# A change to a kernel

A Trainium2 kernel in raw Bass. Each change is traced through the code before it is run; then its result is given, and at the end why.

## The inputs

From the reference program:

~~~python
kernel_name = 'mk_rec_standalone_d1_rec_r8_16b425'
_drawn_inputs = setup_inputs
def setup_inputs(seed: int=0):
    np.random.seed(seed)
    _w = jnp.asarray
    def _rec_inputs():
        import jax
        import jax.numpy as jnp
        _rk = jax.random.key(seed)
        r_input = jax.random.randint(jax.random.fold_in(_rk, 1), (512, 200), 78, 199964, jnp.int32)
        return r_input
    r_input = _rec_inputs()
    def _L0_rec_setup():
        import jax, jax.numpy as jnp
        import numpy as np
        NTOKEN = 25000
        NINP = 64
        def gcn_conv(x, W, b, row, col, num_nodes):
            h = x @ W
            loop = jnp.arange(num_nodes, dtype=row.dtype)
            row_sl = jnp.concatenate([row, loop])
            col_sl = jnp.concatenate([col, loop])
            deg = jax.ops.segment_sum(jnp.ones_like(col_sl, dtype=h.dtype), col_sl, num_segments=num_nodes)
            dinv = jax.lax.rsqrt(jnp.maximum(deg, 1.0))
            norm = dinv[row_sl] * dinv[col_sl]
            msg = h[row_sl] * norm[:, None]
            out = jax.ops.segment_sum(msg, col_sl, num_segments=num_nodes)
            return out + b
        key = jax.random.key(seed)
        k1, k2, k3, k4, k5, k6, k7 = jax.random.split(key, 7)
        B, L, E = (64, 200, 250000)
        inp = jax.random.randint(k1, (B, L), 0, NTOKEN, dtype=jnp.int64 if jax.config.jax_enable_x64 else jnp.int32)
        input_timestamp = jax.random.randint(k2, (B, L), 0, 37500)
        input_id = jax.random.randint(k3, (B,), 0, NTOKEN)
        edge_index = jax.random.randint(k4, (2, E), 0, NTOKEN)
        emb = jax.random.normal(k5, (NTOKEN, NINP), dtype=jnp.float32) * np.sqrt(2.0 / (NTOKEN + NINP))
        emb = emb.at[0].set(0.0)
        W1 = jax.random.normal(k6, (NINP, 2 * NINP), dtype=jnp.float32) * np.sqrt(2.0 / (3 * NINP))
        b1 = jnp.zeros((2 * NINP,), dtype=jnp.float32)
        W2 = jax.random.normal(k7, (2 * NINP, NINP), dtype=jnp.float32) * np.sqrt(2.0 / (3 * NINP))
        b2 = jnp.zeros((NINP,), dtype=jnp.float32)
        return {'input': inp, 'input_timestamp': input_timestamp, 'input_id': input_id, 'edge_index': edge_index, 'emb': emb, 'W1': W1, 'b1': b1, 'W2': W2, 'b2': b2}
    _L0_rec_all = _L0_rec_setup()
    _L0_rec_in = {k: v for k, v in _L0_rec_all.items() if k in ('input_timestamp', 'input_id', 'edge_index', 'emb', 'W1', 'b1', 'W2', 'b2')}
    del _L0_rec_all
    return {'r_input': r_input, 'L0_rec_input_timestamp': _L0_rec_in['input_timestamp'], 'L0_rec_input_id': _L0_rec_in['input_id'], 'L0_rec_edge_index': _L0_rec_in['edge_index'], 'L0_rec_emb': _L0_rec_in['emb'], 'L0_rec_W1': _L0_rec_in['W1'], 'L0_rec_b1': _L0_rec_in['b1'], 'L0_rec_W2': _L0_rec_in['W2'], 'L0_rec_b2': _L0_rec_in['b2']}
def setup_inputs(seed=0):
    import zlib
    import numpy as np
    out = dict(_drawn_inputs(seed))
    spreads = {'L0_rec_b1': (0.0, 0.1), 'L0_rec_b2': (0.0, 0.1)}
    factors = {'L0_rec_emb': 8.0, 'L0_rec_W1': 8.0}
    for name, (base, spread) in spreads.items():
        noise = np.random.default_rng([zlib.crc32(name.encode()), seed]).standard_normal(out[name].shape)
        drawn = base * np.exp(spread * noise) if base else spread * noise
        out[name] = jnp.asarray(drawn.astype(out[name].dtype))
    for name, factor in factors.items():
        out[name] = (out[name] * factor).astype(out[name].dtype)
    return out
~~~

## The kernel

This version passes the check below. Parts that the changes do not touch are left out, as marked.

~~~python
from contextlib import ExitStack
import concourse.bass as bass
from concourse import mybir
F32 = mybir.dt.float32
BF16 = mybir.dt.bfloat16
F16 = mybir.dt.float16
I32 = mybir.dt.int32
U8 = mybir.dt.uint8
U16 = mybir.dt.uint16
ALU = mybir.AluOpType
ACT = mybir.ActivationFunctionType
AX = mybir.AxisListType
P = 128
NODES, FEAT, HID, EDGES = 25000, 64, 128, 250000
LOOKUPS = 512 * 200
NT = -(-NODES // P)
BT = 2
NB = NT // BT
BN = BT * P
ET = 4
EN = ET * P
VP = 4
RW = 512
EP = 125
EC = EDGES // EP
W8 = 8
SORTED = (24, 32, 32, 32, 40, 40, 50)
CHUNKS = len(SORTED)
SORT0 = [sum(SORTED[:c]) for c in range(CHUNKS)]
BATCHED = sum(SORTED)
TILES = [-(-n * W8 * EP // P) for n in SORTED]
GBS = [-(-t // W8) for t in TILES]
GB0 = [sum(GBS[:c]) for c in range(CHUNKS)]
GATHERS = sum(GBS)
VBS = [-(-(t + NB - 1) // W8) for t in TILES]
VB0 = [sum(VBS[:c]) for c in range(CHUNKS)]
BATCHES = sum(VBS)
GT = max(TILES)
WIDTH = [n * W8 for n in VBS]
CV = max(WIDTH)
LAG = (W8 - 1 + NB - 1) // W8
RINGB = 16
RINGT = RINGB * W8
RECIPROCAL = (1 << 18) // RINGT + 1
SLOTS = NB * W8
RANKS = SLOTS // 2
CODE = 4096
HALF = CODE // 2
NIBBLE = 16
SPLIT = 112
OUT_TILES = LOOKUPS // P
OUT_GROUP = 20
OUT_GROUPS = OUT_TILES // OUT_GROUP
OUT_SLOTS = 8
GROUPS = NT // ET
HALF8 = W8 // 2
CREDIT = 2
VISIT_CREDIT = 2 * W8 // 4
ADD_CREDIT = 2 * W8
TRING = 8
RING = 2 * W8
LATE_ADDS = (4, 5, 6, 7)
BEHIND = W8 + len(LATE_ADDS)
FIRST_ALONE = 6
VISITS_AFTER = (0, 4, 8, 10, 8, 8, 12)
ALONE = sum(SORTED[1:]) - FIRST_ALONE + sum(VISITS_AFTER)
UNIT = 4
UNITS = -(-NB // UNIT)
SPAN = 8
FEW = SPAN - 1
SCALED = 14
ON_ACT = (2, 5, 7)
ON_DVE = W8 - len(ON_ACT)
LOW = 2 * P
HIGH = NT // 2
HROW = LOW + 1 + W8
HBUF = 4
HISTW = HBUF * W8 * (HROW + 1) // 2
BY_SIGN = 3
BY_ONEHOT = W8 - BY_SIGN
SHARE = 4
SIGNS = SPAN * BY_SIGN - 1
NOWHERE = 600.0
MARK = 1 << 16
assert NT % ET == 0 and CV <= RW and BATCHED * W8 == EC and GROUPS % 2 and NB == HIGH and BN == LOW and NT % SCALED == 0
assert all(n % SPAN == 0 for n in SORTED[:-1]) and all(n % 2 == 0 for n in SORTED + VISITS_AFTER) and FIRST_ALONE % 2 == 0
assert ALONE <= VB0[CHUNKS - 1] and ALONE + GROUPS <= BATCHES and NB // 2 % 2 and UNITS * SPAN <= SORT0[CHUNKS - 1]
assert OUT_GROUPS * OUT_GROUP == OUT_TILES and OUT_SLOTS * OUT_GROUP <= NT and TRING == W8 and SHARE == HALF8
assert P * NT // NIBBLE + 1 <= HALF and NIBBLE * LOW == CODE and RANKS <= 512 and W8 % SHARE == 0 and HBUF * HIGH <= 2 * NT
assert all(t * RECIPROCAL >> 18 == t // RINGT for t in range(GATHERS * W8)) and GATHERS * W8 * RECIPROCAL < 1 << 23
assert HISTW <= RINGT * FEAT and RINGT <= P and GATHERS * P < 1 << 15
assert CV * P < MARK and MARK // P % RW == 0 and CV <= P * VP and SLOTS + (VP + 4) * NB <= 4 * CV
def dve_rank(k):
    return k - sum(m < k for m in ON_ACT)
def chunk_of(n):
    return max(c for c in range(CHUNKS) if GB0[c] <= n)
def real_tiles(n):
    c = chunk_of(n)
    return min(W8, TILES[c] - (n - GB0[c]) * W8)
def span_parts(c):
    first, end = SORT0[c] // SPAN, (SORT0[c] + SORTED[c]) // SPAN
    cuts = [first] + [x for x in (UNITS - 1, UNITS) if first < x < end] + [end]
    return list(zip(cuts, cuts[1:]))
def unit_block(u):
    return min(u * (UNIT // BT), NB // 2 - UNIT // BT)
def build(nc, r_input, edge_index, embT, W1T, b1, W2, b2, out):
    with ExitStack() as ctx:
        def sb(name, shape, dt):
            return ctx.enter_context(nc.sbuf_tensor(name, shape, dt))
        def sem(name):
            return ctx.enter_context(nc.semaphore(name))
        table = [nc.dram_tensor(f"table{r}", [P * NT, FEAT], F32).ap() for r in range(2)]
        lookup = nc.dram_tensor("lookup", [P * NT + P, FEAT], F32).ap()
        visits_dram = nc.dram_tensor("visits_dram", [2, CHUNKS, P * VP], I32).ap()
        counts_dram = nc.dram_tensor("counts_dram", [CHUNKS, SLOTS], U16).ap()
        acc = sb("acc", [P, NT, FEAT], F32)
        RINGW = RINGT * FEAT
        scratch = sb("scratch", [P, RINGW + 3 * EC], I32)
        rows, cols = (acc[:, a:a + 32, :].bitcast(I32).rearrange("p t f -> p (t f)")[:, 0:EC] for a in (32, 64))
        row_base = acc[:, 96:128, :].bitcast(I32).rearrange("p t f -> p (t f)")[:, 0:EC]
        low_byte, high_byte = (cols.bitcast(U8).rearrange("p (e b) -> p e b", b=4)[:, :, b] for b in range(2))
        digit_i = [scratch[:, RINGW + k * EC:RINGW + (k + 1) * EC] for k in range(2)]
        digit = [d.bitcast(F32) for d in digit_i]
        edge_hi = scratch[:, RINGW + 2 * EC:RINGW + 3 * EC].bitcast(F16)
        ramp = sb("ramp", [P, RW], F16)
        order = sb("order", [P, BN], F16)
        zeros = sb("zeros", [P, 512], F16)
        ones = sb("ones", [P, P], F16)
        before = sb("before", [P, P], BF16)
        after = sb("after", [P, P], BF16)
        itself = sb("itself", [P, P], BF16)
        hi_onehot = sb("hi_onehot", [P, 2, W8, NT], F16)
        lo_rows = scratch[:, 0:HISTW].bitcast(F16).rearrange("p (b j n) -> p b j n", b=HBUF, j=W8)
        hi_rows = hi_onehot[:, :, :, :].rearrange("p b j n -> p (b j n)")[:, 0:HBUF * W8 * HIGH].rearrange("p (b j n) -> p b j n", b=HBUF, j=W8)
        lo_onehot = sb("lo_onehot", [P, 2, W8, P], F16)
        late = sb("late", [P, TRING * CV + 2 * W8 * P + 2 * RING * BN], F16)
        edge_lo = late[:, 0:2 * EC]
        lo_half = late[:, 2 * EC:4 * EC].bitcast(F32)
        emb_sb = late[:, 4 * EC:4 * EC + 4 * UNIT * P // BT].bitcast(F32)
        b1_sb = sb("b1_sb", [HID, 1], F32)
        b2_rep = sb("b2_rep", [P, FEAT], F32)
        w12 = sb("w12", [P, 2 * FEAT], F32)
        c_rep = sb("c_rep", [P, FEAT], F32)
        deg = sb("deg", [P, NT], F32)
        dinv = sb("dinv", [P, NT], F32)
        dtmp = sb("dtmp", [P, NT], F32)
        seed = sb("seed", [P, CHUNKS, SLOTS], U16)
        dec_all = sb("dec", [P, 4 * CV], F32)
        dec = [dec_all[:, k * CV:(k + 1) * CV] for k in range(2)]
        dec_i = [dec_all[:, k * CV:(k + 1) * CV].bitcast(I32) for k in range(2, 4)]
        running = dec_all[:, 0:SLOTS]
        ended = dec_all[:, SLOTS:SLOTS + VP * NB].rearrange("p (k n) -> p k n", k=VP)
        tot, endt = (dec_all[:, SLOTS + (VP + k) * NB:SLOTS + (VP + k + 1) * NB] for k in range(2))
        tot_i, low = (dec_all[:, SLOTS + (VP + k) * NB:SLOTS + (VP + k + 1) * NB].bitcast(I32) for k in range(2, 4))
        visit_no_i = sb("visit_no_i", [P, VP], I32)
        visit_no = sb("visit_no", [P, VP], F32)
        blk_f = sb("blk_f", [P, VP], F32)
        tile_of = sb("tile_of", [P, CHUNKS, VP], F32)
        tile_of_ring = sb("tile_of_ring", [P, VP], F32)
        tile_i = sb("tile_i", [P, VP], I32)
        visit_at = sb("visit_at", [P, 2, CHUNKS * VP], I32)
        ends_batch = sb("ends_batch", [P, 1], F32)
        ends = sb("ends", [P, NB], I32)
        visits = sb("visits", [2, BATCHES * W8], I32)
        blk_onehot = sb("blk_onehot", [P, W8, NB], BF16)
        place_i = sb("place_i", [P, 2, W8], I32)
        prt16 = sb("prt16", [P, W8, 2], F16)
        tcol = sb("tcol", [P, 2, W8], I32)
        prt_onehot = sb("prt_onehot", [P, 2, W8, P], F16)
        at = [0, TRING * CV, TRING * CV + 2 * W8 * P, TRING * CV + 2 * W8 * P + 2 * RING * BN]
        tcol_onehot = late[:, at[0]:at[1]].rearrange("p (r t) -> p r t", r=TRING)
        piece = late[:, at[1]:at[2]].rearrange("p (k j m) -> p k j m", k=2, j=W8)
        source = sb("source", [P, GATHERS * W8], I32)
        target = sb("target", [P, BATCHES * W8], F32)
        w1_sb, w2_sb, b1_rep = (lo_onehot[:, 0, :, :].rearrange("p j m -> p (j m)").bitcast(F32)[:, a:b]
                                for a, b in ((0, 2 * FEAT), (2 * FEAT, 3 * FEAT), (3 * FEAT, 3 * FEAT + P)))
        visit_source = lo_onehot[:, 0, :, :].rearrange("p j m -> p (j m)")[:, 0:2 * CV].bitcast(F32)
        turned = lo_onehot[:, 1, :, :].rearrange("p j m -> p (j m)").bitcast(F32)
        visit_tile = hi_onehot[:, :, :, :].rearrange("p b j n -> p (b j n)")[:, 0:2 * VP * GT].bitcast(F32).rearrange(
            "p (k t) -> p k t", k=VP)
        identity = sb("identity", [P, P], F32)
        target_onehot = late[:, at[2]:at[3]].bitcast(F32).rearrange("p (r n) -> p r n", r=RING)
        distance = sb("distance", [P, 2 * LOW], F16)
        by_group = distance[0:HIGH, :].bitcast(F32)
        sign_half = sb("sign_half", [HIGH, LOW + 1], F32)[:, :]
        summed = sb("summed", [HIGH, 2, CHUNKS, W8], F32)
        counted = sb("counted", [HIGH, CHUNKS, W8], U16)
        zero_col = sb("zero_col", [P, 1], F32)
        one_col = sb("one_col", [P, 1], F32)
        gath = scratch[:, 0:RINGW].bitcast(F32).rearrange("p (k f) -> p k f", k=RINGT)
        ramp_i = target[:, 0:RW].bitcast(I32)
        order_i = target[:, RW:RW + BN].bitcast(I32)
        ask_i = scratch[:, RINGW:RINGW + OUT_TILES]
        spare_row = sb("spare_row", [P, 1], F32)
        ask_f = late[:, 2 * OUT_TILES:4 * OUT_TILES].bitcast(F32)
        out_rows = acc[:, 0:OUT_SLOTS * OUT_GROUP, :].rearrange("p (h k) f -> p h k f", h=OUT_SLOTS)
        ps = ctx.enter_context(nc.psum_tensor("ps", [P, 8, 512], F32))
        rank_ps = ps[:, 0:2, 0:RANKS]
        place_ps = [[ps[:, 2 + k, 0:w] for k in range(2)] for w in WIDTH]
        visit_ps = [ps[:, 4 + k // SHARE, k % SHARE * BT * FEAT:(k % SHARE + 1) * BT * FEAT] for k in range(RING)]
        deg_ps = ps[:, 6, 0:NT]
        onehot_ps, sign_ps = (ps[0:HIGH, k, 0:HROW] for k in (6, 7))
        emb_ps = ps[:, 4, :]
        w_ps = ps[:, 4, :]
        tiles_ps = ps[:, 2, 0:GT]
        turned_ps = ps[0:CV // VP, 3, :]
        cols_loaded = sem("cols_loaded")
        rows_loaded = sem("rows_loaded")
        weights_loaded = sem("weights_loaded")
        ask_loaded = sem("ask_loaded")
        emb_loaded = sem("emb_loaded")
        ints_made = sem("ints_made")
        triangles_made = sem("triangles_made")
        ramps_cast = sem("ramps_cast")
        b1_spread = sem("b1_spread")
        w12_done = sem("w12_done")
        w12_copied = sem("w12_copied")
        emb_multiplied = sem("emb_multiplied")
        emb_copied = sem("emb_copied")
        table_scaled = sem("table_scaled")
        edge_step = sem("edge_step")
        edge_cast = sem("edge_cast")
        halves_made = sem("halves_made")
        hist_onehots = sem("hist_onehots")
        counters_set = sem("counters_set")
        sign_rows = sem("sign_rows")
        sign_copied = sem("sign_copied")
        group_step = sem("group_step")
        turned_degrees = sem("turned_degrees")
        counts_made = sem("counts_made")
        counts_stored = sem("counts_stored")
        counts_spread = sem("counts_spread")
        hist_added = sem("hist_added")
        chunk_counted = sem("chunk_counted")
        counts_copied = sem("counts_copied")
        deg_copied = sem("deg_copied")
        deg_step = sem("deg_step")
        constant_added = sem("constant_added")
        root_taken = sem("root_taken")
        base_step = sem("base_step")
        mark_step = sem("mark_step")
        identity_made = sem("identity_made")
        visits_stored = sem("visits_stored")
        visits_loaded = sem("visits_loaded")
        visit_tiles = sem("visit_tiles")
        turned_made = sem("turned_made")
        turned_copied = sem("turned_copied")
        tiles_made = sem("tiles_made")
        sources_ready = sem("sources_ready")
        rank_zeroed = sem("rank_zeroed")
        rank_seeded = sem("rank_seeded")
        blk_onehots = sem("blk_onehots")
        rank_summed = sem("rank_summed")
        rank_advanced = sem("rank_advanced")
        rank_step = sem("rank_step")
        pieces_ready = sem("pieces_ready")
        tcol_onehots = sem("tcol_onehots")
        columns_placed = sem("columns_placed")
        decode_step = sem("decode_step")
        target_onehots = sem("target_onehots")
        act_onehots = sem("act_onehots")
        distances = sem("distances")
        gathered = [[sem(f"gathered_{which}_{r}") for which in ("even", "odd")] for r in range(2)]
        landed_of = [sem(f"landed_of_{r}") for r in range(2)]
        waits_passed = sem("waits_passed")
# ... lines 266 to 275 left out
        RANK = 6
        DEC = 7
        table_v = [t.rearrange("(g p h) f -> p g h f", p=P, h=BT) for t in table]
        lookup_v = lookup[0:P * NT, :].rearrange("(g p h) f -> p g h f", p=P, h=BT)
        ROUND_TILES = [[sum(real_tiles(m) for m in range(b, n + 1, 2)) for n in range(b, GATHERS, 2)] for b in range(2)]
        def landed(r, n):
            return gathered[r][n % 2], 16 * ROUND_TILES[n % 2][n // 2]
        block = ctx.enter_context(nc.Block())
        @block.sync
        def _(sp):
# ... lines 286 to 295 left out
            def spread_counts(a, b):
                sp.dma_start(counts_dram[a:b, :].rearrange("c (n j) -> n c j", j=W8), counted[:, a:b, :]).then_inc(counts_stored, 16)
                sp.wait_ge(counts_stored, 16 if a == 0 else 2 * 16)
                sp.dma_start(seed[:, a:b, :], counts_dram[a:b, :].rearrange("(a c) k -> a c k", a=1).broadcast_to(
                    [P, b - a, SLOTS])).then_inc(counts_spread, 16)
            for u in range(UNITS):
                if u > 0:
                    sp.wait_ge(emb_multiplied, u)
                for h in range(2):
                    first = (unit_block(u) + h * (NB // 2)) * BN
                    sp.dma_start(emb_sb[h * FEAT:(h + 1) * FEAT, :], embT[:, first:first + UNIT * P]).then_inc(emb_loaded, 16)
                if u == COUNTS_SPAN:
                    sp.wait_ge(counts_made, 1)
                    spread_counts(0, 1)
# ... lines 310 to 321 left out
            def count_landings(r):
                for n in range(GATHERS):
                    sp.wait_ge(*landed(r, n))
                    sp.sem_inc(landed_of[r], P)
# ... lines 326 to 361 left out
                def gather(place, t, batch):
                    pool.indirect_dma_start(
                        out=place, out_offset=None, in_=table[r],
                        in_offset=bass.IndirectOffsetOnAxis(ap=source[:, t:t + 1], axis=0)).then_inc(batch, 16)
# ... lines 366 to 394 left out
        def _(act):
# ... lines 396 to 414 left out
            def sign_batch(s, b, first=BY_ONEHOT):
                act.wait_ge(hist_added, s + 1)
                for j in range(first, W8):
                    act.activation(lo_rows[0:EP, b, j, 0:LOW + 1], ramp[0:EP, 0:LOW + 1], ACT.Sign,
                                   bias=lo_half[0:EP, bass.ds(s * W8 + j, 1)], scale=-1.0).then_inc(sign_rows, 1)
            def sign_span(i):
                for k in range(SPAN):
                    sign_batch(i * SPAN + k, k % HBUF, first=BY_ONEHOT + (k == FEW))
            def copy_unit(u, n):
                act.wait_ge(emb_multiplied, u + 1)
                act.copy(acc[:, :, :].rearrange("p (s t) f -> p s t f", s=2)[:, :, bass.ds(n, UNIT), :],
                         emb_ps.rearrange("p (q s f) -> p s q f", s=2, f=FEAT)).then_inc(emb_copied, 1)
            def copy_counts(c):
                act.wait_ge(hist_added, SORT0[c] + SORTED[c] + HBUF)
                act.copy(summed[:, 0, c, :], onehot_ps[:, LOW + 1:HROW]).then_inc(counts_copied, 1)
                act.copy(summed[:, 1, c, :], sign_ps[:, LOW + 1:HROW]).then_inc(counts_copied, 1)
            for c in range(CHUNKS):
                for a, b in span_parts(c):
# ... lines 433 to 436 left out
                    if a == UNITS - 1:
                        copy_unit(a, unit_block(a) * BT)
                for s in range((SORT0[c] + SORTED[c]) // SPAN * SPAN, SORT0[c] + SORTED[c]):
                    sign_batch(s, s % HBUF)
                copy_counts(c)
            act.activation(sign_half, sign_ps[:, 0:LOW + 1], ACT.Copy, scale=0.5).then_inc(sign_copied, 1)
            def scale_column(s, j, b):
                if j % HALF8 == 0:
                    act.wait_ge(columns_placed, s * 2 + (j // HALF8 + 1))
                for k in range(2):
                    made = act.activation(piece[0:EP, k, j, :], prt_onehot[0:EP, b, j, :], ACT.Copy,
                                          scale=digit[k][0:EP, bass.ds(s * W8 + j, 1)])
                made.then_inc(pieces_ready, 1)
            def act_onehot(g, k, odd):
                n = g * len(ON_ACT) + ON_ACT.index(k)
                act.wait_ge(act_onehots, n + 1)
                act.activation(distance[:, 0:BN], order[:, :], ACT.Abs, bias=target[:, bass.ds(g * W8 + k, 1)], scale=-1.0).then_inc(distances, 1)
                act.wait_ge(distances, n + 1)
                act.wait_ge(visits_multiplied, g * 2 + (k // SHARE + 1 + VISIT_CREDIT - RING // SHARE))
                act.activation(target_onehot[:, odd * W8 + k, :], distance[:, 0:BN], ACT.Relu, bias=one_col[:, 0:1],
                               scale=-1.0).then_inc(act_onehots, 1)
            def columns(s, b, between=None, odd=0):
                for j in range(W8):
                    if j % (W8 // 2) == 0:
                        act.wait_ge(rank_step, s * RANK + (RANK - 1 + j // (W8 // 2)))
                    scale_column(s, j, b)
                    if between is not None and j in (2, 5):
                        act_onehot(between, ON_ACT[1 + j // 5], odd)
            def visit_batch(g, odd):
                for k in ON_ACT:
                    act_onehot(g, k, odd)
            def both(s, b, g, odd):
                act_onehot(g, ON_ACT[0], odd)
                columns(s, b, between=g, odd=odd)
# ... lines 471 to 474 left out
            columns(1, 1)
            for i in range(1, SORTED[0] // 2):
                for b in range(2):
                    columns(i * 2 + b, b)
            g = 0
            for c in range(1, CHUNKS):
                s, end = SORT0[c], SORT0[c] + SORTED[c]
                if c == 1:
                    for i in range(0, FIRST_ALONE // 2):
                        for b in range(2):
                            columns(s + i * 2 + b, b)
                    s += FIRST_ALONE
                    act.wait_ge(decode_step, DEC)
                for i in range(0, (end - s) // 2):
# ... lines 489 to 492 left out
                for a in range(2):
                    act.dma_start(visits_dram[a, c].rearrange("(p k) -> p k", p=P),
                                  visit_at[:, a, c * VP:(c + 1) * VP]).then_inc(visits_stored, 16)
                for k in range(VISITS_AFTER[c]):
                    visit_batch(g + k, k % 2)
                    if k == 0:
                        act.wait_ge(visits_stored, 2 * 16 * (c + 1))
                        act.dma_start(visits[:, VB0[c] * W8:(VB0[c] + VBS[c]) * W8], visits_dram[:, c, 0:VBS[c] * W8]).then_inc(visits_loaded, 16)
                g += VISITS_AFTER[c]
                act.wait_ge(decode_step, (c + 1) * DEC)
            end, ended_at = act.alloc_register("end"), act.alloc_register("ended_at")
            def scale_block(r, n, by, step):
                act.load([ended_at], ends[0:1, bass.ds(n, 1)])
                act.reg_alu(end, ended_at, CODE - 1, ALU.bitwise_and)
                if r == 1:
                    act.reg_alu(end, end, BATCHES * W8, ALU.add)
                act.wait_ge(visits_added, end)
                act.wait_ge(constant_added, n * BT + (r * NT + BT))
                for k in range(BT):
                    tile = acc[:, bass.ds(n * BT + k, 1), :].rearrange("p a f -> p (a f)")
                    act.activation(tile, tile, ACT.Copy, scale=by[:, bass.ds(n * BT + k, 1)]).then_inc(step, 1)
            def store_pair(table, n, step, written):
                act.wait_ge(step, n * ET + ET)
                act.dma_start(table[:, bass.ds(n * (ET // BT), ET // BT), :, :],
                              acc[:, bass.ds(n * ET, ET), :].rearrange("p (g h) f -> p g h f", h=BT)).then_inc(written, 16)
# ... lines 518 to 530 left out
        def _(pe):
            def clear(bank_ap):
                return pe.matmul(bank_ap, zeros[:, 0:P], zeros[:, 0:bank_ap.shape[1]], start=True, stop=False,
                                 skip_group_check=True)
            def add(dst, lhsT, rhs):
                return pe.matmul(dst, lhsT, rhs, start=False, stop=False, skip_group_check=True)
# ... lines 537 to 550 left out
            def count_batch(s, b, signs, first=BY_ONEHOT):
                pe.wait_ge(hist_onehots, s * 2 + 2)
                for j in range(W8):
                    if j == first:
                        pe.wait_ge(sign_rows, signs)
                    last = add(onehot_ps if j < first else sign_ps, hi_rows[0:EP, b, j, :],
                               lo_rows[0:EP, b, j, 0:HROW])
                last.then_inc(hist_added, 1)
            def multiply_unit(u):
                pe.wait_ge(emb_loaded, u * 32 + 32)
                pe.wait_ge(emb_copied, u + 1)
                nodes = emb_sb.rearrange("f (g p h) -> f g h p", p=P, h=BT)
                for q in range(UNIT):
                    last = pe.matmul(emb_ps[:, q * 2 * FEAT:(q + 1) * 2 * FEAT], nodes[:, q // BT, q % BT, :], w12[:, :],
                                     start=True, stop=True)
                last.then_inc(emb_multiplied, 1)
            def count_span(i, with_unit):
                for k in range(SPAN):
                    count_batch(i * SPAN + k, k % HBUF, i * SIGNS + min((k + 1) * BY_SIGN, SIGNS), first=BY_ONEHOT + (k == FEW))
                    if with_unit and k == SPAN // 2 - 1:
                        multiply_unit(i)
            for c in range(CHUNKS):
                if c > 0:
                    pe.wait_ge(counts_copied, 2 * c)
                for a, b in span_parts(c):
                    for i in range(a, b):
                        count_span(i, a < UNITS)
                spans = (SORT0[c] + SORTED[c]) // SPAN
                for s in range(spans * SPAN, SORT0[c] + SORTED[c]):
                    count_batch(s, s % HBUF, spans * SIGNS + (s - spans * SPAN + 1) * BY_SIGN)
            pe.wait_ge(group_step, 2)
            for h in range(2):
# ... lines 583 to 586 left out
            def rank_before(s):
                pe.wait_ge(blk_onehots, s + 1)
                for h in range(2):
                    last = add(rank_ps[:, h, :], before[0:EP, :], halves[0:EP, h, :])
                last.then_inc(rank_summed, 1)
            def rank_rest(s):
                pe.wait_ge(rank_step, s * RANK + 1)
                for counted_by in (after, itself):
                    for h in range(2):
                        last = add(rank_ps[:, h, :], counted_by[0:EP, :], halves[0:EP, h, :])
                last.then_inc(rank_advanced, 1)
            def place_column(s, j, c):
                pe.wait_ge(pieces_ready, s * W8 + (j + 1 + PIECE_CREDIT))
                pe.wait_ge(tcol_onehots, s * W8 + (j + 1))
                for k in range(2):
                    last = add(place_ps[c][k], piece[0:EP, k, j, :], tcol_onehot[0:EP, j % TRING, 0:WIDTH[c]])
                if j % HALF8 == HALF8 - 1:
                    last.then_inc(columns_placed, 1)
            place_of = [pe.alloc_register(f"place_of_{k}") for k in range(W8)]
            needed = pe.alloc_register("needed")
            def load_places(r, g):
                pe.load(place_of, visits[1:2, bass.ds((g - r * BATCHES) * W8, W8)])
                pe.reg_alu(needed, place_of[W8 - 1], (1 << 15) - P, ALU.bitwise_and)
                pe.reg_alu(place_of[W8 - 1], place_of[W8 - 1], P - 1, ALU.bitwise_and)
            def wait_landed(r):
                pe.wait_ge(landed_of[r], needed)
# ... lines 613 to 628 left out
            def plain_batch(r, g, odd, alone=False):
                load_places(r, g)
                wait_landed(r)
                for k in range(W8):
                    multiply_visit(r, g, k, odd, alone)
            def turn_sources(c):
                pe.wait_ge(decode_step, c * DEC + DEC)
                pe.wait_ge(sources_ready, c + 1)
                for k in range(VP):
                    last = pe.matmul(turned_ps[0:WIDTH[c] // VP, k * P:(k + 1) * P],
                                     visit_source.rearrange("p (i k) -> p k i", k=VP)[:, k, 0:WIDTH[c] // VP],
                                     identity[:, :], start=True, stop=True)
                last.then_inc(turned_made, 1)
            def pick_tiles(c):
                pe.wait_ge(turned_copied, c + 1)
                pe.wait_ge(visit_tiles, c * VP + VP)
                for k in range(VP):
                    last = pe.matmul(tiles_ps[:, 0:TILES[c]], turned[0:WIDTH[c] // VP, k * P:(k + 1) * P], visit_tile[0:WIDTH[c] // VP, k, 0:TILES[c]],
                                     start=(k == 0), stop=(k == VP - 1))
                last.then_inc(tiles_made, 1)
            def open_chunk(c):
                if c > 0:
                    pe.wait_ge(sources_ready, c + 1)
                for k in range(2):
                    clear(place_ps[c][k])
# ... lines 654 to 657 left out
            def place_batch(s, c):
                rank_before(s + 1)
                for j in range(W8):
                    place_column(s, j, c)
                    if j == 1:
                        rank_rest(s + 1)
            def both(s, c, g, odd, more=True):
                load_places(0, g)
                if more:
                    rank_before(s + 1)
                wait_landed(0)
                for k in range(W8):
                    multiply_visit(0, g, k, odd)
                    place_column(s, k, c)
                    if more and k == 2:
                        rank_rest(s + 1)
            for i in range(0, SORTED[0] // 2 - 1):
                for b in range(2):
                    place_batch(i * 2 + b, 0)
            place_batch(SORTED[0] - 2, 0)
            pe.wait_ge(rank_seeded, 4)
            place_batch(SORTED[0] - 1, 0)
            pe.wait_ge(identity_made, 1)
            turn_sources(0)
            pick_tiles(0)
            g = 0
            for c in range(1, CHUNKS):
                s, end = SORT0[c], SORT0[c] + SORTED[c]
                open_chunk(c)
                if c == 1:
                    for i in range(0, FIRST_ALONE // 2):
                        for b in range(2):
                            place_batch(s + i * 2 + b, c)
                    s += FIRST_ALONE
                    pe.wait_ge(visits_loaded, 16)
                more = c + 1 < CHUNKS
# ... lines 694 to 701 left out
                turn_sources(c)
                for k in range(VISITS_AFTER[c]):
                    plain_batch(0, g + k, k % 2)
                    if k == 0:
                        pick_tiles(c)
                g += VISITS_AFTER[c]
                pe.wait_ge(visits_loaded, 16 * (c + 1))
            def visits_alone(r, first, count):
                for i in range(0, count // 2):
                    for b in range(2):
                        plain_batch(r, i * 2 + (first + b), (first + b) % 2, alone=True)
                if count % 2:
                    plain_batch(r, first + count - 1, (first + count - 1) % 2, alone=True)
# ... lines 715 to 717 left out
        def _(dve):
# ... lines 719 to 724 left out
            def chain(step, first=0):
                n = [first]
                def link(ins):
                    n[0] += 1
                    ins.then_inc(step, 1)
                    dve.wait_ge(step, n[0])
                return link
            E = slice(0, EP)
# ... lines 733 to 740 left out
            def rows_equal(place, width, of_row, digits):
                pairs = [EP, digits.shape[1], width // 2, 2]
                return dve.tensor_tensor(place.rearrange("p j (w r) -> p j w r", r=2),
                                         of_row.rearrange("p (w r) -> p w r", r=2).unsqueeze(1).broadcast_to(pairs),
                                         digits.unsqueeze(2).broadcast_to(pairs), ALU.is_equal)
# ... lines 746 to 754 left out
            def digit_rows(s, b, first=BY_ONEHOT):
                dve.wait_ge(hist_added, s + 1)
                rows_equal(lo_rows[E, b, 0:first, 0:LOW], LOW, ramp[E, 0:LOW],
                           edge_lo[E, bass.ds(s * (2 * W8), 2 * first)].rearrange("p (j r) -> p j r", r=2)).then_inc(hist_onehots, 1)
                rows_equal(hi_rows[E, b, :, :], HIGH, ramp[E, 0:HIGH],
                           edge_hi[E, bass.ds(s * (2 * W8), 2 * W8)].rearrange("p (j r) -> p j r", r=2)).then_inc(hist_onehots, 1)
            def digit_spans(a, b):
                for i in range(a, b):
                    for k in range(SPAN):
                        digit_rows(i * SPAN + k, k % HBUF, first=BY_ONEHOT + (k == FEW))
            def base_numbers(c, part):
                n = [c * BASE_STEPS + BASE_AT[part]]
                if part > 0:
                    dve.wait_ge(base_step, n[0])
                def step(ins):
                    n[0] += 1
                    ins.then_inc(base_step, 1)
                    if n[0] < c * BASE_STEPS + BASE_AT[part + 1]:
                        dve.wait_ge(base_step, n[0])
# ... lines 774 to 821 left out
            def seed_ranks(c):
                dve.wait_ge(base_step, (c + 1) * BASE_STEPS)
                dve.wait_ge(rank_advanced, SORT0[c] + 1)
                for h in range(2):
                    half = slice(h * W8 // 2, (h + 1) * W8 // 2)
                    dve.tensor_scalar(rank_ps[:, h, :].rearrange("p (j n) -> p j n", n=NB),
                                      seed[:, c, :].rearrange("p (n j) -> p j n", j=W8)[:, half, :],
                                      -1.0, None, ALU.add).then_inc(rank_seeded, 1)
# ... lines 830 to 832 left out
            marked(dve.tensor_scalar(ends_batch[:, :], tile_i[:, 0:1], float(W8 - 1), float(P), ALU.is_equal, ALU.mult))
            digit_spans(0, COUNTS_SPAN)
            dve.wait_ge(counts_copied, 2)
            dve.tensor_tensor(counted[:, 0, :], summed[:, 0, 0, :], summed[:, 1, 0, :], ALU.add).then_inc(counts_made, 1)
            digit_spans(COUNTS_SPAN, BASE_SPAN)
            for k in range(BASE_PARTS):
                base_numbers(0, k)
            dve.wait_ge(rank_zeroed, 1)
            seed_ranks(0)
            digit_spans(BASE_SPAN, BATCHED // SPAN)
            for s in range(BATCHED // SPAN * SPAN, BATCHED):
                digit_rows(s, s % HBUF)
            step = chain(group_step)
# ... lines 846 to 853 left out
            def degrees():
                dve.wait_ge(turned_degrees, 1)
                root(dve.tensor_scalar(deg[:, :].rearrange("p (g h) -> p g h", h=2), deg_ps.rearrange("p (h g) -> p g h", h=2),
                                       1.0, 1.0, ALU.add, ALU.max))
            def roots():
                dve.wait_ge(root_taken, 1)
                root(dve.reciprocal(dinv[:, :], dtmp[:, :]))
                root(dve.tensor_tensor(dtmp[:, :], dinv[:, :], dinv[:, :], ALU.mult))
                root(dve.tensor_tensor(dtmp[:, :], dtmp[:, :], deg[:, :], ALU.mult))
                root(dve.tensor_scalar(dtmp[:, :], dtmp[:, :], -0.5, 1.5, ALU.mult, ALU.add))
                root(dve.tensor_tensor(dinv[:, :], dinv[:, :], dtmp[:, :], ALU.mult))
            def root_products():
                root(dve.tensor_tensor(dtmp[:, :], dinv[:, :], dinv[:, :], ALU.mult))
                root(dve.tensor_tensor(deg[:, :], deg[:, :], dinv[:, :], ALU.mult))
            def scale_table(k):
                tiles = slice(k * SCALED, (k + 1) * SCALED)
                if k == 0:
                    dve.wait_ge(emb_copied, UNITS + 1)
                dve.tensor_tensor(acc[:, tiles, :], acc[:, tiles, :], dinv[:, tiles].unsqueeze(2).broadcast_to([P, SCALED, FEAT]),
                                  ALU.mult).then_inc(table_scaled, 1)
            def constant_tiles(r, row, n, done):
                dve.wait_ge(visits_added, done)
                for k in range(ET):
                    tile = acc[:, bass.ds(n * ET + k, 1), :].rearrange("p a f -> p (a f)")
                    dve.scalar_tensor_tensor(tile, row[:, :], deg[:, bass.ds(n * ET + k, 1)], tile, ALU.mult,
                                             ALU.add).then_inc(constant_added, 1)
                dve.wait_ge(constant_added, n * ET + (r * NT + ET))
            def find_asked():
                step = chain(ask_step)
                dve.wait_ge(ask_loaded, 16)
                step(dve.tensor_scalar(ask_f, ask_i[:, :], 0.0, float(NODES), ALU.is_lt, ALU.mult))
                step(dve.tensor_tensor(ask_f, ask_f, ask_i[:, :], ALU.add))
                step(dve.tensor_scalar(ask_i[:, :], ask_f, 0.0, float(NODES - 1), ALU.max, ALU.min))
                step(dve.tensor_scalar(spare_row[:, :], visit_no[:, 0:1], 1.0 / VP, float(P * NT - (NODES - 1)), ALU.mult, ALU.add))
                step(dve.tensor_scalar(ask_f, ask_f, float(NODES), spare_row[:, 0:1], ALU.is_ge, ALU.mult))
                step(dve.tensor_tensor(ask_i[:, :], ask_i[:, :], ask_f, ALU.add))
            block_of = [dve.alloc_register(f"block_of_{k}") for k in range(W8)]
            def block_onehots(s):
                dve.wait_ge(rank_advanced, s + 1)
                rows_equal(blk_onehot[E, :, :], NB, ramp[E, 0:NB],
                           edge_hi[E, bass.ds(s * (2 * W8), 2 * W8)].rearrange("p (j r) -> p j r", r=2)).then_inc(blk_onehots, 1)
            def least_ranks(s):
                dve.wait_ge(rank_summed, s + 1)
                with nc.allow_low_precision(reason="a whole number"):
                    dve.tensor_reduce(place_i[E, 0, :].rearrange("p (h j) -> p h j", h=2),
                                      rank_ps[E, :, :].rearrange("p h (j n) -> p h j n", n=NB), AX.X,
                                      ALU.min).then_inc(rank_step, 1)
            def cut_places(s, b):
                dve.wait_ge(rank_step, s * RANK + 1)
                dve.tensor_scalar(place_i[E, 1, :], place_i[E, 0, :], P - 1, None, ALU.bitwise_and).then_inc(rank_step, 1)
                dve.tensor_scalar(tcol[E, b, :], place_i[E, 0, :], 7, RW - 1, ALU.logical_shift_right,
                                  ALU.bitwise_and).then_inc(rank_step, 1)
            def cast_places(s):
                dve.wait_ge(rank_step, s * RANK + 2)
                dve.tensor_copy(prt16[E, :, :], place_i[E, 1, :].unsqueeze(2).broadcast_to([EP, W8, 2])).then_inc(rank_step, 1)
            def partition_onehots(s, b, h):
                half = slice(h * W8 // 2, (h + 1) * W8 // 2)
                if h == 0:
                    dve.wait_ge(rank_step, s * RANK + 4)
                    dve.wait_ge(pieces_ready, s * W8 + (PIECE_CREDIT - W8))
                rows_equal(prt_onehot[E, b, half, :], P, ramp[E, 0:P], prt16[E, half, :]).then_inc(rank_step, 1)
            def column_onehot(s, j, b, c):
                if j % HALF8 == 0:
                    dve.wait_ge(columns_placed, s * 2 + (j // HALF8 + 1))
                dve.tensor_scalar(tcol_onehot[E, j % TRING, 0:WIDTH[c]], ramp[E, 0:WIDTH[c]], tcol[E, b, j:j + 1], None,
                                  ALU.is_equal).then_inc(tcol_onehots, 1)
            def load_blocks(r, g):
                dve.load(block_of, visits[0:1, bass.ds((g - r * BATCHES) * W8, W8)])
            def target_onehot_of(r, g, k, odd, alone=False):
                if not alone and k in ON_ACT:
                    return
                dve.wait_ge(visits_multiplied, g * 2 + (k // SHARE + 1 + VISIT_CREDIT - RING // SHARE))
                dve.tensor_scalar(target_onehot[:, odd * W8 + k, :], order[:, :], target[:, bass.ds((g - r * BATCHES) * W8 + k, 1)], None,
                                  ALU.is_equal).then_inc(target_onehots, 1)
            def add_visit(g, k, odd):
                if k % SHARE == 0:
                    dve.wait_ge(visits_multiplied, g * 2 + (k // SHARE + 1 + VISIT_CREDIT))
                dve.wait_ge(visits_added, g * W8 + (k + ADD_CREDIT))
                blk = dve.snap(block_of[k], min_val=0, max_val=NB - 1)
                dst = acc[:, bass.ds(blk * BT, BT), :]
                dve.tensor_tensor(dst, dst, visit_ps[odd * W8 + k].rearrange("p (n f) -> p n f", f=FEAT),
                                  ALU.add).then_inc(visits_added, 1)
            def visit_batch(r, g, odd, late=True, add=True, alone=True):
                for k in range(W8):
                    target_onehot_of(r, g, k, odd, alone)
                    if k < len(LATE_ADDS):
                        if late:
                            add_visit(g - 2, LATE_ADDS[k], odd)
                    elif add:
                        if k == len(LATE_ADDS):
                            load_blocks(r, g - 1)
                        add_visit(g - 1, k - len(LATE_ADDS), 1 - odd)
            def last_adds(r, g, odd):
                for k in LATE_ADDS:
                    add_visit(g - 1, k, 1 - odd)
                load_blocks(r, g)
                for k in range(W8):
                    add_visit(g, k, odd)
            def decode(c):
                dve.wait_ge(columns_placed, (SORT0[c] + SORTED[c]) * 2 + CREDIT)
                n = [0]
                def link(ins):
                    n[0] += 1
                    ins.then_inc(decode_step, 1)
                    if n[0] < DEC:
                        dve.wait_ge(decode_step, c * DEC + n[0])
                w = WIDTH[c]
                link(dve.tensor_scalar(dec_i[0][:, 0:w], place_ps[c][1], float(HALF), None, ALU.add))
                link(dve.tensor_scalar(dec_i[1][:, 0:w], dec_i[0][:, 0:w], 8, None, ALU.logical_shift_right))
                link(dve.tensor_scalar(dec_i[0][:, 0:w], dec_i[0][:, 0:w], LOW - 1, None, ALU.bitwise_and))
                link(dve.scalar_tensor_tensor(dec[1][:, 0:w], place_ps[c][0], float(NIBBLE), dec_i[1][:, 0:w], ALU.mult, ALU.add))
                link(dve.tensor_scalar(visit_source[:, 0:w], dec[1][:, 0:w], -float(NIBBLE), 0.0, ALU.add, ALU.max))
                link(dve.tensor_scalar(dec[0][:, 0:w], place_ps[c][0], 0.0, NOWHERE, ALU.is_equal, ALU.mult))
                link(dve.tensor_tensor(target[:, VB0[c] * W8:(VB0[c] + VBS[c]) * W8], dec[0][:, 0:w], dec_i[0][:, 0:w], ALU.add))
            def spread_tiles(c):
                for k in range(VP):
                    dve.tensor_scalar(visit_tile[0:WIDTH[c] // VP, k, 0:TILES[c]], ramp[0:WIDTH[c] // VP, 0:TILES[c]], tile_of_flat[0:WIDTH[c] // VP, c * VP + k:c * VP + k + 1],
                                      None, ALU.is_equal).then_inc(visit_tiles, 1)
            def copy_turned(c):
                dve.wait_ge(turned_made, c + 1)
                dve.tensor_copy(turned[0:WIDTH[c] // VP, :], turned_ps[0:WIDTH[c] // VP, :]).then_inc(turned_copied, 1)
            def copy_tiles(c):
                dve.wait_ge(tiles_made, c + 1)
                dve.tensor_copy(source[:, GB0[c] * W8:GB0[c] * W8 + TILES[c]], tiles_ps[:, 0:TILES[c]]).then_inc(sources_ready, 1)
            tile_of_flat = tile_of[:, :, :].rearrange("p c k -> p (c k)")
            dve.wait_ge(edge_step, EDGE_STEPS)
            def first_places(s):
                block_onehots(s)
                least_ranks(s)
                cut_places(s, 0)
                cast_places(s)
                for h in range(2):
                    partition_onehots(s, 0, h)
            first_places(0)
            degrees()
            def sort_batch(s, b, c):
                block_onehots(s + 1)
                column_onehot(s, 0, b, c)
                column_onehot(s, 1, b, c)
                least_ranks(s + 1)
                column_onehot(s, 2, b, c)
                cut_places(s + 1, 1 - b)
                column_onehot(s, 3, b, c)
                cast_places(s + 1)
                partition_onehots(s + 1, 1 - b, 0)
                column_onehot(s, 4, b, c)
                partition_onehots(s + 1, 1 - b, 1)
                for j in range(5, W8):
                    column_onehot(s, j, b, c)
            for s in range(SORTED[0]):
                if s == SORTED[0] - 1:
                    seed_ranks(1)
                sort_batch(s, s % 2, 0)
                if s == 1:
                    roots()
                elif 1 < s < 2 + NT // SCALED:
                    scale_table(s - 2)
                if 0 <= s - BASE_FROM < BASE_PARTS:
                    base_numbers(1, s - BASE_FROM)
            decode(0)
            spread_tiles(0)
            copy_turned(0)
            root_products()
            copy_tiles(0)
            def both(s, c, b, g, odd, late=True, add=True, last=False):
                if not last:
                    block_onehots(s + 1)
                target_onehot_of(0, g, 0, odd)
                column_onehot(s, 0, b, c)
                if late:
                    add_visit(g - 2, 4, odd)
                target_onehot_of(0, g, 1, odd)
                if late:
                    add_visit(g - 2, 5, odd)
                column_onehot(s, 1, b, c)
                target_onehot_of(0, g, 3, odd)
                if not last:
                    least_ranks(s + 1)
                if late:
                    add_visit(g - 2, 6, odd)
                column_onehot(s, 2, b, c)
                if not last:
                    cut_places(s + 1, 1 - b)
                if late:
                    add_visit(g - 2, 7, odd)
                column_onehot(s, 3, b, c)
                if add:
                    load_blocks(0, g - 1)
                target_onehot_of(0, g, 4, odd)
                if add:
                    add_visit(g - 1, 0, 1 - odd)
                if not last:
                    cast_places(s + 1)
                column_onehot(s, 4, b, c)
                target_onehot_of(0, g, 6, odd)
                if add:
                    add_visit(g - 1, 1, 1 - odd)
                if not last:
                    partition_onehots(s + 1, 1 - b, 0)
                column_onehot(s, 5, b, c)
                if not last:
                    partition_onehots(s + 1, 1 - b, 1)
                if add:
                    add_visit(g - 1, 2, 1 - odd)
                column_onehot(s, 6, b, c)
                if add:
                    add_visit(g - 1, 3, 1 - odd)
                column_onehot(s, 7, b, c)
            g = 0
            for c in range(1, CHUNKS):
                s, end = SORT0[c], SORT0[c] + SORTED[c]
                more = c + 1 < CHUNKS
                if c == 1:
                    for i in range(0, FIRST_ALONE // 2):
                        for b in range(2):
                            sort_batch(s + i * 2 + b, b, c)
                    s += FIRST_ALONE
                    dve.wait_ge(visits_loaded, 16)
                    for b in range(2):
                        both(s + b, c, b, g + b, b, late=False, add=b > 0)
                    s, g = s + 2, g + 2
                parts = BASE_PARTS if more else 0
                half = (end - s - 2 - parts) // 4 * 2
                if half > 0:
                    for i in range(0, half // 2):
                        for b in range(2):
                            both(s + i * 2 + b, c, b, g + i * 2 + b, b)
                for k in range(parts):
                    both(s + half + k, c, k % 2, g + half + k, k % 2)
                    base_numbers(c + 1, k)
                if end - s - 2 > half + parts:
                    for i in range(0, (end - s - 2 - parts - half) // 2):
                        for b in range(2):
                            both(s + half + parts + i * 2 + b, c, b, g + half + parts + i * 2 + b, b)
                g += end - s
                both(end - 2, c, 0, g - 2, 0)
                if more:
                    seed_ranks(c + 1)
                both(end - 1, c, 1, g - 1, 1, last=not more)
                decode(c)
                spread_tiles(c)
                copy_turned(c)
                for k in range(VISITS_AFTER[c]):
                    visit_batch(0, g + k, k % 2, alone=False)
                    if k == 0:
                        copy_tiles(c)
                g += VISITS_AFTER[c]
                dve.wait_ge(visits_loaded, 16 * (c + 1))
            dve.wait_ge(decode_step, CHUNKS * DEC)
            def constant_batches(r, row, g):
                first = g * W8 + (W8 - BEHIND + ADD_CREDIT)
                for i in range(0, GROUPS // 2):
                    for b in range(2):
                        visit_batch(r, i * 2 + (g + b), (g + b) % 2)
                        constant_tiles(r, row, i * 2 + b, i * (2 * W8) + (first + b * W8))
                visit_batch(r, g + GROUPS - 1, (g + GROUPS - 1) % 2)
                constant_tiles(r, row, GROUPS - 1, first + (GROUPS - 1) * W8)
            def plain_batches(r, g, count):
                for i in range(0, count // 2):
                    for b in range(2):
                        visit_batch(r, i * 2 + (g + b), (g + b) % 2)
                if count % 2:
                    visit_batch(r, g + count - 1, (g + count - 1) % 2)
            constant_batches(0, c_rep, ALONE)
            plain_batches(0, ALONE + GROUPS, BATCHES - ALONE - GROUPS)
            last_adds(0, BATCHES - 1, (BATCHES - 1) % 2)
            dve.wait_ge(visits_added, BATCHES * W8 + ADD_CREDIT)
            find_asked()
            dve.wait_ge(second_written, 16 * GROUPS)
            for b in range(2):
                visit_batch(1, BATCHES + b, (BATCHES + b) % 2, late=False, add=b > 0)
            constant_batches(1, b2_rep, BATCHES + 2)
            plain_batches(1, BATCHES + 2 + GROUPS, BATCHES - 2 - GROUPS)
            last_adds(1, 2 * BATCHES - 1, (2 * BATCHES - 1) % 2)
            dve.wait_ge(visits_added, 2 * BATCHES * W8 + ADD_CREDIT)
PIECE_CREDIT = 2 * W8
BASE_AT = (0, 1, 6, 9, 10, 12, 14, 15, 17, 22, 25)
BASE_STEPS = BASE_AT[-1]
BASE_PARTS = len(BASE_AT) - 1
BASE_FROM = SORTED[0] - 1 - BASE_PARTS
COUNTS_SPAN = 3
BASE_SPAN = 8
ASK_STEPS = 6
EDGE_STEPS = 4
def kernel(**inputs):
    import numpy as np
    import concourse.bacc as bacc
    from concourse.bass_utils import run_bass_kernel_spmd
    emb = np.asarray(inputs["L0_rec_emb"])
    embT = np.zeros((FEAT, NT * P), emb.dtype)
    embT[:, 0:NODES] = emb.T
    arrays = {
        "r_input": np.ascontiguousarray(np.asarray(inputs["r_input"]).reshape(-1)),
        "edge_index": np.ascontiguousarray(inputs["L0_rec_edge_index"]),
        "embT": embT,
        "W1T": np.ascontiguousarray(np.asarray(inputs["L0_rec_W1"]).T),
        "b1": np.ascontiguousarray(inputs["L0_rec_b1"]),
        "W2": np.ascontiguousarray(inputs["L0_rec_W2"]),
        "b2": np.ascontiguousarray(inputs["L0_rec_b2"]),
    }
    nc = bacc.Bacc("TRN2", target_bir_lowering=False, num_devices=1)
    args = [nc.dram_tensor(name, a.shape, mybir.dt.from_np(a.dtype), kind="ExternalInput").ap() for name, a in arrays.items()]
    args.append(nc.dram_tensor("out", [LOOKUPS, FEAT], F32, kind="ExternalOutput").ap())
    build(nc, *args)
    r = run_bass_kernel_spmd(nc, [arrays], core_ids=[0])
    return r.results[0]["out"].reshape(512, 200, FEAT)
~~~

## The check

Each version is built for the chip and then run in the instruction-level simulator with its race detector on. The run must end, and the outputs must be finite and agree with the reference within bounds. A version can fail by a data race, a semaphore race, a deadlock, NaN or inf, wrong values, a read of memory that it has not written, or a refusal by the build. The simulator fills memory that was never written with NaN and refuses most reads of bytes that still belong to an earlier tile.

## Change 1, to the kernel above

~~~diff
--- before.py
+++ after.py
@@ -24,7 +24,7 @@
 EP = 125
 EC = EDGES // EP
 W8 = 8
-SORTED = (24, 32, 32, 32, 40, 40, 50)
+SORTED = (32, 40, 40, 40, 40, 32, 26)
 CHUNKS = len(SORTED)
 SORT0 = [sum(SORTED[:c]) for c in range(CHUNKS)]
 BATCHED = sum(SORTED)
@@ -61,8 +61,8 @@
 RING = 2 * W8
 LATE_ADDS = (4, 5, 6, 7)
 BEHIND = W8 + len(LATE_ADDS)
-FIRST_ALONE = 6
-VISITS_AFTER = (0, 4, 8, 10, 8, 8, 12)
+FIRST_ALONE = 8
+VISITS_AFTER = (0, 12, 12, 12, 14, 16, 8)
 ALONE = sum(SORTED[1:]) - FIRST_ALONE + sum(VISITS_AFTER)
 UNIT = 4
 UNITS = -(-NB // UNIT)
@@ -1131,7 +1131,7 @@
 BASE_STEPS = BASE_AT[-1]
 BASE_PARTS = len(BASE_AT) - 1
 BASE_FROM = SORTED[0] - 1 - BASE_PARTS
-COUNTS_SPAN = 3
+COUNTS_SPAN = SORTED[0] // SPAN
 BASE_SPAN = 8
 ASK_STEPS = 6
 EDGE_STEPS = 4
~~~

### Trace

1. The hunks.
 - `SORTED` becomes (32, 40, 40, 40, 40, 32, 26). It drives TILES, GBS, VBS, WIDTH, CV, chunk bases, `late`, `dec`, `place_ps`, `visits`, `target` and `source`.
 - `FIRST_ALONE` goes 6→8 and `VISITS_AFTER` becomes (0, 12, 12, 12, 14, 16, 8). They set which visit batch `g` runs beside which sort batch, and `ALONE`.
 - `COUNTS_SPAN` goes 3→`SORTED[0] // SPAN` = 4. It touches `counts_copied`, `counts_made` and the `emb_sb` load order.

2. Derived sizes.
 - The sum is 250, and 250·8 = 2000 = EC.
 - TILES = 250, 313, 313, 313, 313, 250, 204. GBS = 32, 40, 40, 40, 40, 32, 26, so GATHERS = 250.
 - VBS = 44, 52, 52, 52, 52, 44, 38, so BATCHES = 334 and VB0 = 0, 44, 96, 148, 200, 252, 296.
 - WIDTH is 352, 416 or 304; CV = 416 (was 488).
 - ALONE = 218 − 8 + 74 = 284.

3. Do the asserts hold? 284 ≤ 296; 284 + 49 = 333 ≤ 334; UNITS·SPAN = 200 ≤ 224; 250·128 = 32000 < 32768; 2000·2049 < 2^23; 784 + 8·98 = 1568 ≤ 1664. The first six chunk sizes divide by 8, and all counts are even. They hold.

4. Aliases. `late` has 8·416 + 2048 + 8192 = 13568 elements; `emb_sb` ends at 9024 and `ask_f` at 3200. `visit_source` needs 832 of 1024, and `visit_tile` 8·313 = 2504 of 3136. `late` and `dec` shrink by 1152 bytes each, more than `target`, `visits` and `source` grow, so space is no fault.

5. Histogram. Could `COUNTS_SPAN` = 4 stall? DVE issues `digit_spans(0, 4)`, 32 batches, then waits `counts_copied` 2. `copy_counts(0)` waits `hist_added` 32 + 4, which those batches supply with the HBUF credit. SP at u = 4 has passed `emb_multiplied` 4 (unit 3, span 3) and issued unit 4's load before `wait_ge(counts_made, 1)`. No cycle exists. With 3, DVE would have waited on batches it had not issued, so the edit is needed.

6. Span cuts. Chunk spans are 0–4, 4–9, 9–14, 14–19, 19–24, 24–28, 28–31. Chunk 5 is cut into (24, 25) and (25, 28); `a == UNITS - 1` is met once and `a < UNITS` ends at 25. The ACT loop body is left out, but the cuts suit its printed tail.

7. DVE sorting. BASE_FROM = 21, so `base_numbers(1, …)` runs at s = 21..30, before `seed_ranks(1)` at s = 31. For c = 1: half = 8, then 10 parts, then 10; with the first two and the last two that is 32. For c = 2: 14 + 10 + 14 + 2 = 40. For c = 6: 12 + 12 + 2 = 26. Parities stay even.

8. Does every visit batch `g` run after its row of `visits` is loaded? Chunk c's row is written by ACT's `act.dma_start(visits[:, VB0[c] * W8:…]…).then_inc(visits_loaded, 16)`, issued at k = 0 of VISITS_AFTER[c]. The printed PE and DVE waits for it, `wait_ge(visits_loaded, 16 * (c + 1))`, stand after the whole `for k in range(VISITS_AFTER[c])` loop. Hence `g` after chunk c must not exceed VB0[c]:
 - c = 1: 32 + 12 = 44, limit 44.
 - c = 2: 84 + 12 = 96, limit 96.
 - c = 3: 136 + 12 = 148, limit 148.
 - c = 4: 188 + 14 = 202, limit 200.
 - c = 5: 234 + 16 = 250, limit 252.
 - c = 6: 276 + 8 = 284, limit 296.
 
 The old values gave 30, 70, 112, 160, 208, 270 against 36, 80, 124, 168, 220, 272. Chunk 4 now breaks a limit no assert states, since only the last chunk is asserted.

9. Follow c = 4, k = 12, 13. `plain_batch(0, 200, 0)` calls `load_places`, so PE loads `visits[1:2, 1600:1608]`, the first columns of chunk 4's row. PE last waited `visits_loaded` 64, covering chunks 0–3. DVE, in batch 201, runs `load_blocks(0, 200)` on `visits[0:1, 1600:1608]`, also before its wait for 80.

10. Does another chain order them? ACT one-hots for batches 188–199 show that ACT issued the DMA, not that it landed. The Trainium skill's DMA engines page ties "data landed" to the full completion increment, here the fifth 16 on `visits_loaded`. `wait_landed` comes after the register load and concerns gathers. `multiply_visit` and the pool code are partly left out; the printed gather reads `source`, not `visits`. No printed line closes the gap.

11. The other operands of batch 200 are ordered. `target` columns from 1600 come from `decode(4)`; PE passed `decode_step` 35 in `turn_sources(4)`, and ACT follows through `visits_multiplied`. `source` is ready through `copy_tiles(4)` at k = 0. Only `visits` is exposed.

12. Weighing. The missing order exists on every schedule, although twelve batches of delay probably let the DMA land first with right numbers. A race detector would still see the DMA write and the PE register load of `visits` unordered. Stale or unwritten bytes are the less likely face of the same fault. The forecast is a data race on `visits` at batch 200.

Verdict before the run: it fails with a data race (chance of passing: 8 in 100).

### Result

The version failed with a data race.

~~~text
RaceCondition: Single-core race (core 0)
READ(visits) without proper synchronization with prior op WRITE(visits) that updates visits_loaded to 80, but this READ only waited on visits_loaded >= 64. The prior op is SDMA packets on HWDGE queue of Activation (qActDynamicHW) engines 0,1 (#11 on engine 0).
Prior Instruction I-25219 : ACT DMACopy wait:S[visits_stored]>=160 out=[dt.int32@visits_set+1600:[[2672, 2], [1, 416]]] in=[dt.int32@visits_dram_set+2048:[[3584, 2], [1, 416]]] queue=qActDynamicHW mode=Copy oob_is_err=True cce_op=AluOpType.bypass single_packet=False ant_dge_precooked=True  update:S[visits_loaded]+=16
Current Instruction I-58537 :  PE TensorLoad out=[R[PE_place_of_0], R[PE_place_of_1], R[PE_place_of_2], R[PE_place_of_3], R[PE_place_of_4], R[PE_place_of_5], R[PE_place_of_6], R[PE_place_of_7]] in=[dt.int32@visits_set+4272:[[2672, 1], [1, 8]]] 
~~~

## Trying a fix

Steps 8 and 9 found this: the PE load at `visits_set+4272`, 2672 + 1600, is batch 200's row-1 column, read after `visits_loaded` 64 instead of 80. `VISITS_AFTER` must end chunk 4 by `VB0[4]`; moving two batches to chunk 5 preserves `ALONE`.

~~~diff
--- before.py
+++ after.py
@@ -63,5 +63,5 @@
 BEHIND = W8 + len(LATE_ADDS)
 FIRST_ALONE = 8
-VISITS_AFTER = (0, 12, 12, 12, 14, 16, 8)
+VISITS_AFTER = (0, 12, 12, 12, 12, 18, 8)
 ALONE = sum(SORTED[1:]) - FIRST_ALONE + sum(VISITS_AFTER)
 UNIT = 4
~~~

Chunk 4 now ends at 188 + 12 = 200, its limit; chunk 5 at 232 + 18 = 250, under 252; chunk 6 at 284, under 296. Both PE and DVE then reach batch 200 after waiting for 80. Counts stay even and `ALONE` stays 284, so the asserts and array sizes are unchanged. The remaining risk is a later fault in chunks 5 and 6, or in left-out pool lines, that the race hid; it weighs little. Chance of passing: 88 in 100.

The patched version passed the check.

The run confirms that ending chunk 4 at 200 and chunk 5 at 250 removes the race and uncovers no second fault in the simulator; the patched version was not run on a chip. It cures the fault by putting batches 200 and 201 behind an existing wait. It gives up two visit batches after chunk 4 and adds two after chunk 5. "must end chunk 4 by `VB0[4]`" holds only while the wait follows the loop: PE and DVE could instead wait inside it.

## Why change 1 failed

The rule that decides the case is on the Trainium skill's DMA page: only the full increment shows that data has landed. Here that is `visits_loaded` 80, and the message shows that PE had waited only for 64. The old schedule kept this order because the batch count after each chunk stayed below that chunk's `VB0`. The missing order is real on a chip. Whether the delay would hide it there was not run.

The trace in hindsight. The forecast was right. Step 8 decided it by comparing g after each chunk with `VB0`, and step 9 named the very PE load that the message blames; its DVE `load_blocks(0, 200)` is exposed in the same way but is not in the message. The result settles step 10's doubt whether left-out code orders the PE load: it does not. Step 6 also touched left-out lines, and the verdict did not rest on it. ACT issues the DMA after its one-hots of batch 188, so in step 10 only those of batches 189–199 show it issued, and eleven batches, not step 12's twelve, lie between that issue and batch 200. Step 12's guess that the DMA probably lands first stays untested. The patched version respects every limit in step 8.

To carry over. When a change to `SORTED`, `FIRST_ALONE` or `VISITS_AFTER` shifts the schedule, compare the running batch count after each chunk with that chunk's `VB0`, because the wait for its `visits` columns stands after the loop and the asserts check only the last chunk.
